# Quantised gated cross-attention followed by two mixture-of-experts feed-forward layers

A Trainium2 kernel in raw Bass, and a series of changes to it. Each change is traced through the code, then its result is given.

The kernel normalises sixteen tiles of tokens, projects queries, keys and values, runs attention over 256 (tile, head) pairs, and then runs two routed expert layers; outside attention, the ledger of per-engine semaphores, with further semaphores for the DMAs, orders the work. In attention the tensor engine interleaves three streams: score blocks for the row maxima in banks 0 to 2, score units for the exponentials in banks 3 to 6, and value sums in bank 7. The vector engine reduces the maxima and normalises finished tiles, the scalar engine takes exponentials into three `weight8` slots, the sync engine transposes them by DMA, and the pool engine makes biases and widens the weights into three `weight` slots. Counting semaphores such as `s_max`, `s_exp`, `s_turn`, `s_wide`, `s_val` and `s_ofree` order the streams. `LEAD` sets how many score blocks run ahead of the units, and `BEHIND` sets how many heads the value sums trail them.

## The inputs

The reference program's inputs, by name, type and shape:

~~~text
x: float32 [16, 128, 256]
ctx_2048: float32 [16, 128, 256]
g_xattn: float32 [2]
g_ffn: float32 [2]
L0_xattn_Wq: float32 [256, 256]
L0_xattn_bq: float32 [256]
L0_xattn_Wkv: float32 [256, 512]
L0_xattn_bkv: float32 [512]
L0_xattn_Wp: float32 [256, 256]
L0_xattn_bp: float32 [256]
L0_ffn_w_norm: float32 [256]
L0_ffn_w_router: float32 [256, 32]
L0_ffn_w_gate: float32 [32, 256, 176]
L0_ffn_w_up: float32 [32, 256, 176]
L0_ffn_w_down: float32 [32, 176, 256]
L0_ffn_sw_gate: float32 [256, 704]
L0_ffn_sw_up: float32 [256, 704]
L0_ffn_sw_down: float32 [704, 256]
L0_ffn_w_shared_gate: float32 [256, 1]
L1_xattn_time_decay: float32 [256]
L1_xattn_time_first: float32 [256]
L1_ffn_gate_w: float32 [256, 8]
L1_ffn_w_gate: float32 [8, 256, 176]
L1_ffn_w_up: float32 [8, 256, 176]
L1_ffn_w_down: float32 [8, 176, 256]
L1_ffn_sw_gate: float32 [256, 352]
L1_ffn_sw_up: float32 [256, 352]
L1_ffn_sw_down: float32 [352, 256]
~~~

## The kernel

This version passes the check below. Parts that the changes do not touch are left out, as marked.

~~~python
from contextlib import ExitStack, contextmanager
import numpy as np
import concourse.bass as bass
from concourse import mybir
ALU = mybir.AluOpType
ACT = mybir.ActivationFunctionType
AX = mybir.AxisListType
F32 = mybir.dt.float32
BF16 = mybir.dt.bfloat16
F16 = mybir.dt.float16
U8 = mybir.dt.uint8
U16 = mybir.dt.uint16
U32 = mybir.dt.uint32
ds = bass.ds
P = 128
ROUND = 12582912.0
LN_EPS = 1e-5
RMS_EPS = 1e-6
FAR = float(1 << 20)
class Mark:
    def __init__(self, name, rel, loop):
        self.name, self.rel, self.loop = name, rel, loop
class Loop:
    def __init__(self, number, i, n, per, start):
        self.number, self.i, self.n, self.per, self.start, self.open = number, i, n, per, start, True
class Ledger:
    HEAD_START = 1024
    def __init__(self, nc, ctx):
        self.nc = nc
        self.engines = {"pe": nc.tensor, "dve": nc.vector, "act": nc.scalar, "pool": nc.gpsimd, "sp": nc.sync}
        self.sem = {n: ctx.enter_context(nc.semaphore(f"finished_{n}")) for n in ("pe", "dve", "act", "pool")}
# ... lines 32 to 37 left out
    def done(self, name, instruction):
        self.count[name] += 1
        instruction.then_inc(self.sem[name], 1)
        return Mark(name, self.count[name], self.loop)
# ... lines 42 to 68 left out
    def run(self, name, after, build):
        self.wait(name, after)
        return self.done(name, build(self.engines[name]))
# ... lines 72 to 84 left out
    def meet(self):
        marks = [Mark(n, self.count[n], None) for n in self.sem]
        for waiter in self.engines:
            self.wait(waiter, marks)
def program(nc, a, out, stop=None):
    x, ctx_in = a["x"], a["ctx_2048"]
    B, T, C = x.shape
    NT = B
    NTOK = NT * T
    H = 16
    HD = C // H
    CK = C // P
    NPAIR = H // 2
    KB = 64
    E0, K0, F0 = a["L0_ffn_w_gate"].shape[0], 4, a["L0_ffn_w_gate"].shape[2]
    CAP = 128
# ... lines 101 to 103 left out
    FC = F0 // 2
    G = 4
    NG = NT // G
    assert T == P and F0 == F1 and CK == 2 and NTOK == 2048
    dispatched = nc.dram_tensor("dispatched_rows", [E0 * CAP, C], F32).ap()
    answered = nc.dram_tensor("answered_rows", [E0 * CAP, C], F32).ap()
    NBLOCKS1 = -(-(NTOK * K1 // P + E1) // 8) * 8
    dispatched1 = nc.dram_tensor("dispatched_rows_1", [NBLOCKS1 * P, C], F32).ap()
    answered1 = nc.dram_tensor("answered_rows_1", [NBLOCKS1 * P, C], F32).ap()
    ZEROED = (E0 * CAP + NBLOCKS1 * P) // 512
    with ExitStack() as whole:
        led = Ledger(nc, whole)
        def sem(name):
            return whole.enter_context(nc.semaphore(name))
        def dve(after, build):
            return led.run("dve", after, build)
        def act(after, build):
            return led.run("act", after, build)
        def pool(after, build):
            return led.run("pool", after, build)
        def buffers(stack):
            return lambda name, shape, dt=F32: stack.enter_context(nc.sbuf_tensor(name, shape, dt))
        sb = buffers(whole)
        bank = whole.enter_context(nc.psum_tensor("bank", [P, 8, 512], F32))
        def flat(b0, b1):
            return bank[:, b0:b1, :].rearrange("p b n -> p (b n)")
        def matmuls(after, groups):
            led.wait("pe", after)
            for dst, terms in groups:
                for n, (lhsT, rhs) in enumerate(terms):
                    mm = nc.tensor.matmul(dst, lhsT, rhs, start=(n == 0), stop=(n == len(terms) - 1))
            return led.done("pe", mm)
        def transposes(after, pairs, ident):
            led.wait("pe", after)
            for dst, src in pairs:
                mm = nc.tensor.transpose(dst, src, ident)
            return led.done("pe", mm)
        def previous_iteration(waiter, *names):
            for n in names:
                led.wait(waiter, [Mark(n, led.loop.per[n], led.loop)], back=1)
# ... lines 144 to 164 left out
        with ExitStack() as attention:
# ... lines 166 to 173 left out
            with ExitStack() as prepare:
# ... lines 175 to 189 left out
                def fetch_tokens(g):
                    nc.sync.dma_start(x_sb[:, g * G:(g + 1) * G, :], xr[:, g * G:(g + 1) * G, :]).then_inc(s_x[g], 16)
                    nc.scalar.dma_start(ctx_sb[:, g * G:(g + 1) * G, :], cr[:, g * G:(g + 1) * G, :]).then_inc(s_ctx[g], 16)
# ... lines 193 to 209 left out
                pool([], lambda e: e.memset(ones_row[:], 1.0))
                m_pad = [pool([], lambda e: e.memset(qrep[:, :, :, 3 * HD:KB], 0.0)),
                         pool([], lambda e: e.memset(ksplit[:, :, :, 3 * HD:KB], 0.0))]
                m_z = pool([], lambda e: e.memset(zeros[:], 0.0))
                led.wait("sp", [m_z])
                for rows in [dispatched[512 * r:512 * (r + 1), :] for r in range(E0 * CAP // 512)] + \
                            [dispatched1[512 * r:512 * (r + 1), :] for r in range(NBLOCKS1 * P // 512)]:
                    nc.sync.dma_start(rows.rearrange("(p f) c -> p (f c)", p=P), zeros[:]).then_inc(s_zero, 16)
                m_eps = dve([], lambda e: e.memset(eps_ln[:], LN_EPS))
                dve([], lambda e: e.memset(eps_rms[:], RMS_EPS))
                def tile_stats(t, ready):
                    return dve(ready, lambda e: e.bn_stats(stats[:, t, :], x_sb[:, t, :]))
                def layer_stats(m, t0=0, t1=NT):
                    led.wait("dve", [m])
                    for t in range(t0, t1):
                        m = dve([], lambda e: e.bn_aggr(mv[:, t, :], stats[:, t, :]))
                    m = act([m, m_eps], lambda e: e.activation(std[:, t0:t1], mv[:, t0:t1, 1], ACT.Sqrt, bias=eps_ln[:], scale=1.0))
                    m = dve([m], lambda e: e.reciprocal(rstd[:, t0:t1], std[:, t0:t1]))
                    return dve([m], lambda e: e.scalar_tensor_tensor(nmr[:, t0:t1], mv[:, t0:t1, 0], -1.0, rstd[:, t0:t1], ALU.mult, ALU.mult))
                def first_stats(t0, t1):
                    for t in range(t0, t1):
                        if t % G == 0:
                            nc.vector.wait_ge(s_x[t // G], 16)
                        m = tile_stats(t, [])
                    return layer_stats(m, t0, t1)
# ... lines 235 to 240 left out
                M = {}
                def turned_in(src, banks, after):
                    return transposes(after, [(flat(*banks)[:, (c * G + k) * P:(c * G + k + 1) * P], src[:, k, c * P:(c + 1) * P])
                                              for c in range(CK) for k in range(G)], ident[:])
                def project(m_in, srcT, w, c0, bias, banks):
                    return matmuls(m_in, [(flat(*banks)[:, k * C:(k + 1) * C],
                                           [(ones_row[:], bias[:])] + [(srcT[:, c, k * P:(k + 1) * P], w[:, c, c0:c0 + C]) for c in range(CK)])
                                          for k in range(G)])
                def inputs(g):
                    led.wait("dve", [M.get(("turn x", g - 1)), first_stats(0, G) if g == 0 else m_stats])
                    for k in range(G):
                        t = g * G + k
# ... lines 253 to 259 left out
                def q_products(g):
                    M["q product", g] = project([M["x turned", g], M.get(("q read", g - 1))], xnT, wq, 0, bq_row, (2, 4))
                def k_products(g):
                    cT = ctxT[:, :, g * G * P:(g + 1) * G * P]
                    M["k product", g] = project([M["c turned", g], M.get(("k read", g - 1))], cT, wkv, 0, bk_row, (4, 6))
                def v_products(g):
                    cT = ctxT[:, :, g * G * P:(g + 1) * G * P]
                    m = matmuls([], [(bank[:, c, :], [(wkv[:, k, C + c * P:C + (c + 1) * P], cT[:, k, :]) for k in range(CK)]) for c in range(CK)])
                    for c in range(CK):
                        M["v out", g] = act([m], lambda e: e.activation(vT[:, c, g * G * P:(g + 1) * G * P], bank[:, c, :], ACT.Identity,
                                                                        bias=bv[:, c:c + 1], scale=1.0))
                def value_maxima(g):
                    M["v max", g] = dve([M["v out", g]], lambda e: e.tensor_reduce(vmax[:, :, g], vT[:, :, g * G * P:(g + 1) * G * P], AX.X, ALU.max,
                                                                                   apply_absolute_value=True))
                def quantise(m_in, banks, premult, sc, rc, y):
                    src = flat(*banks).rearrange("p (t h d) -> p (t h) d", t=G, h=H)
                    m = dve([m_in], lambda e: e.tensor_reduce(rc, src, AX.X, ALU.max, apply_absolute_value=True))
                    m_s = dve([m], lambda e: e.tensor_scalar(sc, rc, premult / 127.0, 1e-8, ALU.mult, ALU.max))
                    m = dve([m_s], lambda e: e.reciprocal(rc, sc))
                    if premult != 1.0:
                        m = dve([m], lambda e: e.tensor_scalar(rc, rc, premult, None, ALU.mult))
                    m_y = dve([m], lambda e: e.tensor_tensor(y, src, rc.unsqueeze(2).broadcast_to([P, G * H, HD]), ALU.mult))
                    m = dve([m_y], lambda e: e.tensor_scalar(y, y, 127.0, -127.0, ALU.min, ALU.max))
                    return m_s, m_y, m
                def heads(buffer):
                    return buffer[:].rearrange("p t (h d) -> p (t h) d", h=H)
                def thirds(buffer, r):
                    return buffer[:, :, :, r * HD:(r + 1) * HD].rearrange("p t h d -> p (t h) d")
                def quantise_q(g):
                    sc = sq_all[:, g * G * H:(g + 1) * G * H]
                    m_s, M["q read", g], m = quantise(M["q product", g], (2, 4), 0.25, sc, small[:, 0, :], heads(y1))
                    pool([m_s], lambda e: e.tensor_scalar(nsq_all[:, g * G * H:(g + 1) * G * H], sc, -1.0, None, ALU.mult))
                    m = dve([m, M.get(("q thrice", g - 1))], lambda e: e.tensor_scalar(qint[:], y1[:], ROUND, -ROUND, ALU.add, ALU.add))
                    led.wait("act", [m, M.get(("q back", g - 1, 3))])
                    for r in range(3):
                        M["q thrice", g] = act([], lambda e: e.copy(thirds(qrep, r), heads(qint)))
                def quantise_k(g):
                    sc = small[:, 1, :]
                    _, M["k read", g], m = quantise(M["k product", g], (4, 6), 1.0, sc, small[:, 2, :], heads(y2))
                    m = dve([m], lambda e: e.tensor_scalar(y2[:], y2[:], ROUND, -ROUND, ALU.add, ALU.add))
                    m = dve([m], lambda e: e.tensor_tensor(heads(y2), heads(y2), sc.unsqueeze(2).broadcast_to([P, G * H, HD]), ALU.mult))
                    m = act([m, M.get(("k turn", g - 1, 3))], lambda e: e.copy(thirds(ksplit, 0), heads(y2)))
                    m = dve([m], lambda e: e.tensor_tensor(heads(y2), heads(y2), thirds(ksplit, 0), ALU.subtract))
                    m = act([m], lambda e: e.copy(thirds(ksplit, 1), heads(y2)))
                    M["k split", g] = dve([m], lambda e: e.tensor_tensor(thirds(ksplit, 2), heads(y2), thirds(ksplit, 1), ALU.subtract))
                def turn_back(what, g, m_in, src, put):
                    for k in range(G):
                        view = bank[:, 6 + k % 2, :].bitcast(BF16)
                        m = transposes([m_in, M.get("bank free %d" % (k % 2))],
                                       [(view[:, p * P:(p + 1) * P], src[:, k, 2 * p:2 * p + 2, :].rearrange("p h d -> p (h d)"))
                                        for p in range(NPAIR)], ident_b[:])
                        M[what + " turn", g, k] = m
                        M[what + " back", g, k] = M["bank free %d" % (k % 2)] = put(g, k, m, view.rearrange("p (a n) -> p a n", a=NPAIR))
                def put_q(g, k, m, view):
                    return act([m], lambda e: e.copy(qT_all[:, :, (g * G + k) * P:(g * G + k + 1) * P], view))
                def put_k(g, k, m, view):
                    first = g * G * P + (k // 2) * 2 * P + k % 2
                    return dve([m], lambda e: e.tensor_copy(kT[:, :, first:first + 2 * P - 1:2], view))
                inputs(0)
                m_stats = first_stats(G, NT)
# ... lines 320 to 340 left out
                m_tanh = act([], lambda e: e.activation(tgates[:], gates[:], ACT.Tanh))
                nc.vector.wait_ge(s_wp, 32)
                sv, rv = small[:, 0, 0:CK], small[:, 1, 0:CK]
                m = dve([], lambda e: e.tensor_reduce(sv, vmax[:], AX.X, ALU.max))
                m_sv = dve([m], lambda e: e.tensor_scalar(sv, sv, 1.0 / 127.0, 1e-8, ALU.mult, ALU.max))
                m = dve([m_sv], lambda e: e.reciprocal(rv, sv))
                vint = ctx_sb[:].rearrange("p t c -> p (t c)").bitcast(BF16)[:, 0:CK * NTOK].rearrange("p (c n) -> p c n", c=CK)
                for c in range(CK):
                    mc = dve([m], lambda e: e.tensor_scalar(vT[:, c, :], vT[:, c, :], rv[:, c:c + 1], 127.0, ALU.mult, ALU.min))
                    mc = dve([mc], lambda e: e.tensor_scalar(vT[:, c, :], vT[:, c, :], -127.0, ROUND, ALU.max, ALU.add))
                    mc = dve([mc], lambda e: e.tensor_scalar(vint[:, c, :], vT[:, c, :], -ROUND, None, ALU.add))
                    for b in range(2):
                        view = bank[:, 2 * c + b, :].bitcast(BF16)
                        mt = transposes([mc], [(view[:, k * P:(k + 1) * P], vint[:, c, (8 * b + k) * P:(8 * b + k + 1) * P]) for k in range(8)], ident_b[:])
                        act([mt], lambda e: e.copy(v_sb[:, 8 * b:8 * b + 8, c * P:(c + 1) * P], view.rearrange("p (k n) -> p k n", k=8)))
                    dve([m_sv], lambda e: e.tensor_scalar(wp[:, c, :], wp[:, c, :], sv[:, c:c + 1], None, ALU.mult))
                dve([m_tanh], lambda e: e.tensor_scalar(bp_all[:], bp_all[:], tgates[:, 0:1], None, ALU.mult))
                led.meet()
            attn = sa("attn", [P, NT, C])
            weight8 = sa("weight8", [P, 3, NTOK], U8)
            turned8 = sa("turned8", [P, 3, NTOK // 256, P], U16)
            weight = sa("weight", [P, 3, NTOK // 256, P, 2], BF16)
            query2 = sa("query2", [P, 2, H, P], BF16)
            NBLOCK = NTOK // 512
            NHEAD = NT * H
            NBLK = NHEAD * NBLOCK
            NUNIT = 2 * NHEAD
            top = sa("top", [P, NBLK])
            shift = sa("shift", [P, NHEAD])
            bias = sa("bias", [P, NHEAD])
            norm = sa("norm", [P, 2, H, 2])
            rnorm = sa("rnorm", [P, 2, H])
            LN255 = float(np.log(255.0))
            LEAD, BEHIND = 6 * NBLOCK, 5
            unit = [flat(3, 5), flat(5, 7)]
            s_blk, s_max = sem("score_blocks_for_maximum"), sem("maxima_taken")
            s_shift, s_scaled, s_bias = sem("group_maxima_joined"), sem("shifts_scaled"), sem("biases_ready")
            s_unit, s_exp = sem("score_units_ready"), sem("exponentials_finished")
            s_turn = [sem(f"weights_turned_{k}") for k in range(3)]
            s_wide, s_val = sem("weights_widened"), sem("head_values_summed")
            s_ofree, s_rn, s_rnv = sem("tile_outputs_taken"), sem("normalisers_added"), sem("normalisers_inverted")
            s_qz, s_q2 = sem("padded_queries_zeroed"), [sem(f"padded_queries_copied_{k}") for k in range(2)]
            m_bias = pool([], lambda e: e.tensor_tensor(x_sb[:], x_sb[:], bp_all[:].unsqueeze(1).broadcast_to([P, NT, C]), ALU.add))
            def half(n):
                return slice(KB * (n % 2), KB * (n % 2) + KB)
            def last_reduction(block):
                return 2 * (block // 3) + (1 if block % 3 == 2 else 0)
            NRED = last_reduction(NBLK - 1) + 1
            group_of = [(0, 2), (2, 2)] + [(n, 4) for n in range(4, NHEAD, 4)]
            group_end = {last_reduction(NBLOCK * (n0 + k) - 1): (n0, k) for n0, k in group_of}
            group_index = {n: i for i, (n0, k) in enumerate(group_of) for n in range(n0, n0 + k)}
            tile_end = {last_reduction(NBLOCK * (H * (t + 1) + BEHIND + 1) + LEAD): t for t in range(NT)}
            def fill_maxima(pe, block, count):
                for b in range(block, min(block + count, NBLK)):
                    j, k = divmod(b, 3)
                    if j > 0:
                        pe.wait_ge(s_max, 2 * j - 1 if k < 2 else 2 * j)
                    pair, kb, parity = b // (2 * NBLOCK), b % (2 * NBLOCK) // 2, b % 2
                    n = 2 * pair + parity
                    t, h = divmod(n, H)
                    if k == 2:
                        pe.wait_ge(s_q2[t % 2], 32 * (t // 2 + 1))
                        q, rows = query2[:, t % 2, h, :], slice(0, P)
                    else:
                        q, rows = qT_all[half(h), h // 2, t * P:(t + 1) * P], half(h)
                    pe.matmul(bank[:, k, :], q, kT[rows, h // 2, kb * 512:(kb + 1) * 512], start=True, stop=True).then_inc(s_blk, 1)
                return min(block + count, NBLK)
            def fill_unit(pe, u):
                if u >= NUNIT:
                    return u
                n, first = u // 2, u % 2 * 1024
                t, h = divmod(n, H)
                if u % (2 * H) == 0:
                    pe.wait_ge(s_q2[t % 2], 32 * (t // 2 + 1))
                if u >= 2:
                    pe.wait_ge(s_exp, u - 1)
                for v in range(2):
                    mm = pe.matmul(unit[u % 2][:, v * 512:(v + 1) * 512], query2[:, t % 2, h, :],
                                   kT[:, h // 2, first + v * 512:first + (v + 1) * 512], start=True, stop=True)
                mm.then_inc(s_unit, 1)
                return u + 1
            def sum_values(pe, step, count, u):
                for step in range(step, step + count):
                    m, r = divmod(step, NT)
                    t, h = divmod(m, H)
                    if m >= NHEAD or u < NUNIT and m + BEHIND + (2 if h == 0 else 1) > u // 2:
                        return step
                    if r == 0:
                        pe.wait_ge(s_wide, m + 1)
                        if h == 0 and t > 0:
                            pe.wait_ge(s_ofree, t)
                    mm = pe.matmul(bank[:, 7, h * HD:(h + 1) * HD], weight[:, m % 3, r // 2, :, r % 2], v_sb[:, r, h * HD:(h + 1) * HD],
                                   start=(r == 0), stop=(r == NT - 1))
                    if r == NT - 1:
                        mm.then_inc(s_val, 1)
                return step + 1
            def attention_tensor(pe):
                block, u, step = fill_maxima(pe, 0, LEAD), 0, 0
                while block < NBLK or u < NUNIT or step < NT * NHEAD:
                    block = fill_maxima(pe, block, 2)
                    u = fill_unit(pe, u)
                    block = fill_maxima(pe, block, 1)
                    step = sum_values(pe, step, 9, u)
                    block = fill_maxima(pe, block, 2)
                    u = fill_unit(pe, u)
                    block = fill_maxima(pe, block, 1)
                    step = sum_values(pe, step, 9, u)
                    u = fill_unit(pe, u)
                    step = sum_values(pe, step, 9, u)
            def attention_vector(ve):
                for r in range(max(max(tile_end), NRED) + 1):
                    if r < NRED:
                        first = 3 * (r // 2) + 2 * (r % 2)
                        count = min(2 if r % 2 == 0 else 1, NBLK - first)
                        ve.wait_ge(s_blk, first + count)
                        ve.tensor_reduce(top[:, first:first + count], bank[:, first % 3:first % 3 + count, :], AX.X, ALU.max).then_inc(s_max, 1)
                    if r - 1 in group_end:
                        n0, k = group_end[r - 1]
                        ve.wait_ge(s_max, r)
                        ve.tensor_reduce(shift[:, n0:n0 + k], top[:, NBLOCK * n0:NBLOCK * (n0 + k)].rearrange("p (a b c) -> p a c b", b=NBLOCK, c=2),
                                         AX.X, ALU.max).then_inc(s_shift, 1)
                    if r in tile_end:
                        t = tile_end[r]
                        ve.wait_ge(s_rn, t + 1)
                        ve.reciprocal(rnorm[:, t % 2, :], rnorm[:, t % 2, :]).then_inc(s_rnv, 1)
                        ve.wait_ge(s_rnv, t + 1)
                        ve.wait_ge(s_val, H * (t + 1))
                        ve.tensor_tensor(attn[:, t, :].rearrange("p (h d) -> p h d", h=H),
                                         bank[:, 7, 0:C].rearrange("p (h d) -> p h d", h=H),
                                         rnorm[:, t % 2, :].unsqueeze(2).broadcast_to([P, H, HD]), ALU.mult).then_inc(s_ofree, 1)
            def attention_scalar(ac):
                for n in range(NHEAD):
                    t, h = divmod(n, H)
                    ac.wait_ge(s_bias, group_index[n] + 1)
                    if n >= 3:
                        ac.wait_ge(s_turn[n % 3], 16 * (n // 3))
                    if h == 0 and t >= 2:
                        ac.wait_ge(s_rn, t - 1)
                    for u in range(2):
                        ac.wait_ge(s_unit, 2 * n + u + 1)
                        ac.activation(weight8[:, n % 3, u * 1024:(u + 1) * 1024], unit[u], ACT.Exp, bias=bias[:, n:n + 1],
                                      scale=sq_all[:, n:n + 1], accum_out=norm[:, t % 2, h, u:u + 1]).then_inc(s_exp, 1)
            def pad_queries(sp, t):
                for parity in range(2):
                    rows = slice(KB * parity, KB * parity + KB)
                    sp.dma_start(query2[rows, t % 2, parity:H:2, :], qT_all[rows, :, t * P:(t + 1) * P]).then_inc(s_q2[t % 2], 16)
            def attention_sync(sp):
                sp.wait_ge(s_qz, 1)
                pad_queries(sp, 0)
                for n in range(NHEAD):
                    t, h = divmod(n, H)
                    if h == 1 and t + 1 < NT:
                        if t > 0:
                            sp.wait_ge(s_max, last_reduction(NBLOCK * H * t - 1) + 1)
                            sp.wait_ge(s_exp, 2 * H * t)
                        pad_queries(sp, t + 1)
                    sp.wait_ge(s_exp, 2 * n + 2)
                    if n >= 3:
                        sp.wait_ge(s_wide, n - 2)
                    sp.dma_start_transpose(turned8[:, n % 3, :, :], weight8[:, n % 3, :].bitcast(U16)).then_inc(s_turn[n % 3], 16)
            def make_biases(po, i):
                n0, k = group_of[i]
                sh = shift[:, n0:n0 + k]
                po.wait_ge(s_shift, i + 1)
                po.tensor_tensor(sh, sh, nsq_all[:, n0:n0 + k], ALU.mult).then_inc(s_scaled, 1)
                po.wait_ge(s_scaled, i + 1)
                po.tensor_scalar(bias[:, n0:n0 + k], sh, LN255, None, ALU.add).then_inc(s_bias, 1)
            def attention_pool(po):
                po.memset(query2[:], 0.0).then_inc(s_qz, 1)
                for i in range(3):
                    make_biases(po, i)
                for n in range(NHEAD):
                    if n % 4 == 3 and n // 4 + 3 < len(group_of):
                        make_biases(po, n // 4 + 3)
                    po.wait_ge(s_turn[n % 3], 16 * (n // 3 + 1))
                    if n >= 3:
                        po.wait_ge(s_val, n - 2)
                    po.tensor_copy(weight[:, n % 3, :, :, :].rearrange("p c q two -> p (c q two)"),
                                   turned8[:, n % 3, :, :].rearrange("p c q -> p (c q)").bitcast(U8)).then_inc(s_wide, 1)
                    t, h = divmod(n, H)
                    if h == H - 1:
                        if t >= 2:
                            po.wait_ge(s_ofree, t - 1)
                        po.wait_ge(s_exp, 2 * (n + 1))
                        po.tensor_tensor(rnorm[:, t % 2, :], norm[:, t % 2, :, 0], norm[:, t % 2, :, 1], ALU.add).then_inc(s_rn, 1)
            attention_tensor(nc.tensor)
            attention_vector(nc.vector)
            attention_scalar(nc.scalar)
            attention_sync(nc.sync)
            attention_pool(nc.gpsimd)
            nc.vector.wait_ge(s_ofree, NT)
            nc.tensor.wait_ge(s_ofree, NT)
            nc.scalar.wait_ge(s_ofree, NT)
            led.meet()
            aT = sa("aT", [P, 2, CK, G * P])
            def turn_attention(g, free):
                m = transposes([free], [(flat(2 * (g % 2), 2 * (g % 2) + 2)[:, (c * G + k) * P:(c * G + k + 1) * P],
                                         attn[:, g * G + k, c * P:(c + 1) * P]) for c in range(CK) for k in range(G)], ident[:])
                return [act([m], lambda e: e.copy(aT[:, g % 2, 0, :], bank[:, 2 * (g % 2), :])),
                        dve([m], lambda e: e.tensor_copy(aT[:, g % 2, 1, :], bank[:, 2 * (g % 2) + 1, :]))]
            added = {}
            turned = {0: turn_attention(0, None)}
            for g in range(NG):
                out_banks = flat(4 + 2 * (g % 2), 6 + 2 * (g % 2))
                if g + 1 < NG:
                    turned[g + 1] = turn_attention(g + 1, product if g else None)
                product = matmuls(turned[g] + [added.get(g - 2)], [(out_banks[:, k * C:(k + 1) * C],
                                                                    [(aT[:, g % 2, c, k * P:(k + 1) * P], wp[:, c, :]) for c in range(CK)])
# ... lines 549 to 554 left out
            led.meet()
        def turn_and_route(make, rows, destT, w=None, n=0, logits=None):
            made = {g: make(g) for g in range(2)}
            read, copied = {}, {}
            for g in range(NG + 1):
                if g < NG:
                    b = 2 * (g % 2)
                    m = transposes([made[g]] + read.get(g - 2, []), [(flat(b, b + 2)[:, (c * G + k) * P:(c * G + k + 1) * P], rows[:, g * G + k, c * P:(c + 1) * P])
                                                                     for c in range(CK) for k in range(G)], ident[:])
                    read[g] = [act([m], lambda e: e.copy(destT[:, 0, g * G * P:(g + 1) * G * P], bank[:, b, :])),
                               dve([m], lambda e: e.tensor_copy(destT[:, 1, g * G * P:(g + 1) * G * P], bank[:, b + 1, :]))]
                    if g + 2 < NG:
                        made[g + 2] = make(g + 2)
                if w is not None and g > 0:
                    r = g - 1
                    m = matmuls(read[r] + [copied.get(r - 2)], [(bank[:, 4 + r % 2, k * n:(k + 1) * n],
# ... lines 571 to 573 left out
        def load(s, dst, src):
            nc.sync.dma_start(dst, src).then_inc(s, 16)
# ... lines 576 to 586 left out
        def nothing_read():
            return {("gate", 0): None, ("gate", 1): None, ("up", 0): None, ("up", 1): None, "hidden": None, "n": 0}
        def top_experts(sr, logits, E, K, tag, ready):
            pr = sr(tag + "pr", [P, NT, E])
            top8, idx8 = sr(tag + "top8", [P, NT, 8]), sr(tag + "idx8", [P, NT, 8], U32)
# ... lines 592 to 595 left out
            mi = pool([mi], lambda e: e.tensor_copy(iota_f[:], iota_i[:]))
            m = dve(ready, lambda e: e.tensor_reduce(r1[:], logits, AX.X, ALU.max))
            m = dve([m], lambda e: e.tensor_tensor(pr[:], logits, r1[:].unsqueeze(2).broadcast_to([P, NT, E]), ALU.subtract))
            m = act([m], lambda e: e.activation(pr[:], pr[:], ACT.Exp))
# ... lines 600 to 603 left out
            for t in range(NT):
                m = dve([], lambda e: e.max(top8[:, t, :], pr[:, t, :]))
            led.wait("dve", [m])
            for t in range(NT):
# ... lines 608 to 611 left out
            return top8, hot, m
        def route(tag, stack, logits, E, K, ready, capacity, dest, wts, owner=None, put=None):
            s = buffers(stack)
            before, every = s(tag + "before", [P, P], BF16), s(tag + "every", [P, P], BF16)
            mask, prefix = s(tag + "mask", [P, NT, E], BF16), s(tag + "prefix", [P, 2, NT, E], BF16)
            first, slot = s(tag + "first", [P, E]), s(tag + "slot", [P, NT, E])
            picked, destf = s(tag + "picked", [P, NT * K, E]), s(tag + "destf", [P, NT * K])
            mc = pool([], lambda e: e.memset(every[:], 1.0))
            mc = pool([mc], lambda e: e.affine_select(out=before[:], in_=every[:], compare_op=ALU.is_gt, fill=0.0, base=0,
                                                      pattern=[[1, P]], channel_multiplier=-1))
            top8, hot, m = top_experts(s, logits, E, K, tag, ready)
            hot4 = hot[:].rearrange("p (t k) e -> p t k e", k=K)
            with nc.allow_low_precision(reason="counts up to 16 are exact in bfloat16"):
# ... lines 625 to 639 left out
            if capacity is not None:
                first_i, far = s(tag + "first_i", [P, E], U32), s(tag + "far", [P, NT, E])
                mf = pool([], lambda e: e.iota(first_i[:], pattern=[[capacity, E]], base=0, channel_multiplier=0))
                mf = pool([mf], lambda e: e.tensor_copy(first[:], first_i[:]))
                m1 = dve([m], lambda e: e.tensor_scalar(far[:], place, float(capacity), FAR, ALU.is_ge, ALU.mult))
                m = dve([m, mf], lambda e: e.tensor_tensor(slot[:], place, first[:].unsqueeze(1).broadcast_to([P, NT, E]), ALU.add))
                m = dve([m, m1], lambda e: e.tensor_tensor(slot[:], slot[:], far[:], ALU.add))
            else:
                nblocks = owner.shape[1]
                blocks, upto, one = s(tag + "blocks", [P, E]), s(tag + "upto", [P, E]), s(tag + "one", [P, E])
# ... lines 650 to 656 left out
                mu = dve([mb, mo], lambda e: e.tensor_tensor_scan(upto[:], one[:], blocks[:], 0.0, ALU.mult, ALU.add))
                mf = dve([mu], lambda e: e.tensor_tensor(first[:], upto[:], blocks[:], ALU.subtract))
                mf = dve([mf], lambda e: e.tensor_scalar(first[:], first[:], float(P), None, ALU.mult))
                mp = dve([mu, mn], lambda e: e.tensor_tensor(past[:], upto[:].unsqueeze(1).broadcast_to([P, nblocks, E]),
                                                             num[:].unsqueeze(2).broadcast_to([P, nblocks, E]), ALU.is_le))
                mp = dve([mp], lambda e: e.tensor_reduce(own[:], past[:], AX.X, ALU.add))
                mp = dve([mp], lambda e: e.tensor_scalar(own[:], own[:], float(E - 1), None, ALU.min))
                dve([mp], lambda e: e.tensor_copy(owner, own[:]))
                m = dve([m, mf], lambda e: e.tensor_tensor(slot[:], place, first[:].unsqueeze(1).broadcast_to([P, NT, E]), ALU.add))
            m = dve([m], lambda e: e.tensor_tensor(picked[:].rearrange("p (t k) e -> p t k e", k=K), hot4,
                                                   slot[:].unsqueeze(2).broadcast_to([P, NT, K, E]), ALU.mult))
            m = dve([m], lambda e: e.tensor_reduce(destf[:], picked[:], AX.X, ALU.add))
            m_r = m
            m_d = dve([m], lambda e: e.tensor_copy((dest if put is None else put)[:].rearrange("p t k -> p (t k)"), destf[:]))
            if capacity is not None:
                dve([m_r], lambda e: e.tensor_scalar(dest[:].rearrange("p t k -> p (t k)"), destf[:], float(E * capacity - 1), None, ALU.min))
                m = dve([m], lambda e: e.scalar_tensor_tensor(wts[:], destf[:].rearrange("p (t k) -> p t k", k=K), float(E * capacity),
                                                              top8[:, :, 0:K], ALU.is_lt, ALU.mult))
            else:
                m = dve([], lambda e: e.tensor_copy(wts[:], top8[:, :, 0:K]))
            return m_d
        def dispatch(s_done, dest, K, rows, target, m_d):
            led.wait("pool", [m_d])
            for t in range(NT):
                for k in range(K):
                    nc.gpsimd.indirect_dma_start(out=target, out_offset=bass.IndirectOffsetOnAxis(ap=dest[:, t, k:k + 1], axis=0),
                                                 in_=rows[:, t, :], in_offset=None, bounds_check=target.shape[0] - 1,
                                                 oob_is_err=False).then_inc(s_done, 16)
# ... lines 685 to 699 left out
        def expert_blocks(tag, stack, nblocks, source, target, load_weights, weights):
# ... lines 701 to 723 left out
            with led.repeat(nblocks // TURN, **count) as i:
                m = {}
                def need(waiter, *steps):
                    for step, s in steps:
                        if s >= 0:
                            led.wait(waiter, [m[step, s]])
                        else:
                            engine, rel = place[step, s + TURN]
                            led.wait(waiter, [Mark(engine, rel, led.loop)], back=1)
                def fetch(s):
                    need("sp", ("answer", s - SLOTS))
                    load(s_ew[s % SLOTS], erow[:, s % SLOTS, :], source[ds((i * TURN + s) * P, P), :])
                    return 16 * (1 + load_weights(s % SLOTS, i * TURN + s, s_ew[s % SLOTS]))
                def rows(s):
                    n = fetched.pop(s)
                    nc.tensor.wait_ge(s_ew[s % SLOTS], n)
# ... lines 740 to 752 left out
                def turn(s):
                    need("pe", ("h", s), ("hT", s - 2))
                    m["turn", s] = transposes([], [(bank[0:FC, 4 + s % 2, c * P:(c + 1) * P], eh[:, s % 2, c * FC:(c + 1) * FC]) for c in range(2)], ident[:])
                    need("dve", ("turn", s), ("answer", s - 2))
                    m["hT", s] = dve([], lambda e: e.tensor_copy(ehT[:, s % 2, :, :].rearrange("p c n -> p (c n)"), bank[0:FC, 4 + s % 2, 0:2 * P]))
# ... lines 758 to 772 left out
        def combine(tag, stack, K, source, dest, wts, acc, tgate, shared, store=None):
# ... lines 774 to 776 left out
            for t in range(NT):
                for k in range(K):
                    nc.gpsimd.indirect_dma_start(out=got[:, t, k, :], out_offset=None, in_=source,
                                                 in_offset=bass.IndirectOffsetOnAxis(ap=dest[:, t, k:k + 1], axis=0),
                                                 bounds_check=source.shape[0] - 1, oob_is_err=False).then_inc(s_got[t], 16)
            def add(first, after=()):
                m = {}
                led.wait("dve", after)
# ... lines 785 to 807 left out
        with ExitStack() as ffn:
# ... lines 809 to 817 left out
            def shared0(i, before_acc=(), between=None):
                return shared_block(i, xT, lambda c, k: swg[:, k, c * P:(c + 1) * P], lambda c, k: swu[:, k, c * P:(c + 1) * P],
                                    lambda c: swd[:, c, :], WID0, hT, sil, acc, sgate, list(before_acc), between)
            with ExitStack() as routing:
# ... lines 822 to 833 left out
                m = [pool([], lambda e: e.memset(swg[:, :, FS0:], 0.0)), pool([], lambda e: e.memset(swu[:, :, FS0:], 0.0)),
                     pool([], lambda e: e.memset(swd[:, NW0 - 1, :], 0.0))]
                led.wait("sp", m)
                load(s_wf, swg[:, :, 0:FS0], a["L0_ffn_sw_gate"].rearrange("(c p) n -> p c n", p=P))
                load(s_wf, swu[:, :, 0:FS0], a["L0_ffn_sw_up"].rearrange("(c p) n -> p c n", p=P))
# ... lines 839 to 850 left out
                def scaled(g):
                    for t in range(g * G, (g + 1) * G):
                        m = dve([], lambda e: e.scalar_tensor_tensor(rows0[:, t, :], acc[:, t, :], rinv[:, t:t + 1], wn[:], ALU.mult, ALU.mult))
                    return m
# ... lines 855 to 875 left out
                def load_expert(s, e, signal):
                    load(signal, wgu[:, s, :, 0, :], a["L0_ffn_w_gate"][e].rearrange("(c p) n -> p c n", p=P))
                    load(signal, wgu[:, s, :, 1, :], a["L0_ffn_w_up"][e].rearrange("(c p) n -> p c n", p=P))
                    load(signal, wdn[:, s, :, :], a["L0_ffn_w_down"][e].rearrange("(c p) n -> p c n", p=FC))
                    return 3
# ... lines 881 to 883 left out
            with ExitStack() as combining:
                last_stats = combine("c0_", combining, K0, answered, dest, wts, acc, tgates[:, 2:3], shared0)
                led.meet()
        def normalised(rows, m_stats):
            led.wait("dve", [m_stats])
            def make(g):
                for t in range(g * G, (g + 1) * G):
                    m = dve([], lambda e: e.tensor_scalar(rows[:, t, :], x_sb[:, t, :], rstd[:, t:t + 1], nmr[:, t:t + 1], ALU.mult, ALU.add))
                return m
            return make
# ... lines 894 to 957 left out
        with ExitStack() as ffn1:
# ... lines 959 to 968 left out
            def shared1(i, before_acc=(), between=None):
                return shared_block(i, xT1, lambda c, k: v1g[:, k, c * P:c * P + WID1[c]], lambda c, k: v1u[:, k, c * P:c * P + WID1[c]],
                                    lambda c: v1d[0:WID1[c], c, :], WID1, hT1, sil1, acc1, None, list(before_acc), between)
            with ExitStack() as routing1:
# ... lines 973 to 980 left out
                for e in range(E1):
                    load(s_w1, w1gu[:, e, :, 0:F1], a["L1_ffn_w_gate"][e].rearrange("(c p) n -> p c n", p=P))
                    load(s_w1, w1gu[:, e, :, F1:], a["L1_ffn_w_up"][e].rearrange("(c p) n -> p c n", p=P))
                    load(s_w1, w1d[:, e, :, :], a["L1_ffn_w_down"][e].rearrange("(c p) n -> p c n", p=FC))
                nc.tensor.wait_ge(s_v1, 16 * (3 + len(WID1)))
                m_stats = layer_stats(last_stats)
                turn_and_route(normalised(rows1, m_stats), rows1, xT1, w1r, E1, logits1)
# ... lines 988 to 998 left out
            with ExitStack() as experts1:
                nc.tensor.wait_ge(s_w1, 16 * 3 * E1)
                expert_of = {}
                def weights1(s, block):
                    if s not in expert_of or expert_of[s][0] is not led.loop or expert_of[s][2] == 2:
                        expert_of[s] = [led.loop, nc.tensor.value_load(owner[0:1, ds(block, 1)], min_val=0, max_val=E1 - 1), 0]
                    expert_of[s][2] += 1
                    r = expert_of[s][1]
                    return lambda k: w1gu[:, r, k, :], lambda c: w1d[:, r, c, :]
                expert_blocks("x1_", experts1, NBLOCKS1, dispatched1, answered1, lambda s, block, signal: 0, weights1)
                led.meet()
                def store(t, m):
                    led.wait("sp", [m])
                    nc.sync.dma_start(outr[:, t:t + G, :], x_sb[:, t:t + G, :]).then_inc(s_out, 16)
                combine("c1_", experts1, K1, answered1, dest1, wts1, acc1, tgates[:, 3:4], shared1, store)
                nc.sync.wait_ge(s_out, 16 * NG)
                led.meet()
def kernel(**inputs):
# ... lines 1017 to 1021 left out
    for name, value in inputs.items():
        arrays[f"in_{name}"] = _np.ascontiguousarray(value)
        args[name] = nc.dram_tensor(f"in_{name}", arrays[f"in_{name}"].shape, mybir.dt.from_np(arrays[f"in_{name}"].dtype),
                                    kind="ExternalInput").ap()
    result = nc.dram_tensor("result", inputs["x"].shape, F32, kind="ExternalOutput").ap()
# ... lines 1027 to 1029 left out
~~~

## The check

Each version is built for the chip and then run in the instruction-level simulator with its race detector on. The run must end, and the outputs must be finite and agree with the reference within bounds. A version can fail by a data race (a PSUM bank conflict among them), a semaphore race, a deadlock, NaN or inf, wrong values, a read of memory that it has not written, or a refusal by the build. The simulator fills memory that was never written with NaN and refuses most reads of bytes that still belong to an earlier tile.

## Change 1, to the kernel above

~~~diff
--- before.py
+++ after.py
@@ -371,7 +371,7 @@
             norm = sa("norm", [P, 2, H, 2])
             rnorm = sa("rnorm", [P, 2, H])
             LN255 = float(np.log(255.0))
-            LEAD, BEHIND = 6 * NBLOCK, 5
+            LEAD, BEHIND = 7 * NBLOCK, 5
             unit = [flat(3, 5), flat(5, 7)]
             s_blk, s_max = sem("score_blocks_for_maximum"), sem("maxima_taken")
             s_shift, s_scaled, s_bias = sem("group_maxima_joined"), sem("shifts_scaled"), sem("biases_ready")
@@ -389,7 +389,7 @@
             group_of = [(0, 2), (2, 2)] + [(n, 4) for n in range(4, NHEAD, 4)]
             group_end = {last_reduction(NBLOCK * (n0 + k) - 1): (n0, k) for n0, k in group_of}
             group_index = {n: i for i, (n0, k) in enumerate(group_of) for n in range(n0, n0 + k)}
-            tile_end = {last_reduction(NBLOCK * (H * (t + 1) + BEHIND + 1) + LEAD): t for t in range(NT)}
+            tile_end = {last_reduction(NBLOCK * (H * (t + 1) + BEHIND + 2) + LEAD): t for t in range(NT)}
             def fill_maxima(pe, block, count):
                 for b in range(block, min(block + count, NBLK)):
                     j, k = divmod(b, 3)
@@ -398,12 +398,8 @@
                     pair, kb, parity = b // (2 * NBLOCK), b % (2 * NBLOCK) // 2, b % 2
                     n = 2 * pair + parity
                     t, h = divmod(n, H)
-                    if k == 2:
-                        pe.wait_ge(s_q2[t % 2], 32 * (t // 2 + 1))
-                        q, rows = query2[:, t % 2, h, :], slice(0, P)
-                    else:
-                        q, rows = qT_all[half(h), h // 2, t * P:(t + 1) * P], half(h)
-                    pe.matmul(bank[:, k, :], q, kT[rows, h // 2, kb * 512:(kb + 1) * 512], start=True, stop=True).then_inc(s_blk, 1)
+                    pe.matmul(bank[:, b % 3, :], qT_all[half(h), h // 2, t * P:(t + 1) * P], kT[half(h), h // 2, kb * 512:(kb + 1) * 512],
+                              start=True, stop=True).then_inc(s_blk, 1)
                 return min(block + count, NBLK)
             def fill_unit(pe, u):
                 if u >= NUNIT:
@@ -420,33 +416,33 @@
                 mm.then_inc(s_unit, 1)
                 return u + 1
             def sum_values(pe, step, count, u):
-                for step in range(step, step + count):
+                ready = NT * (u // 2 - BEHIND if u < NUNIT else NHEAD)
+                for step in range(step, max(step, min(step + count, ready))):
                     m, r = divmod(step, NT)
                     t, h = divmod(m, H)
-                    if m >= NHEAD or u < NUNIT and m + BEHIND + (2 if h == 0 else 1) > u // 2:
-                        return step
                     if r == 0:
                         pe.wait_ge(s_wide, m + 1)
-                        if h == 0 and t > 0:
-                            pe.wait_ge(s_ofree, t)
-                    mm = pe.matmul(bank[:, 7, h * HD:(h + 1) * HD], weight[:, m % 3, r // 2, :, r % 2], v_sb[:, r, h * HD:(h + 1) * HD],
-                                   start=(r == 0), stop=(r == NT - 1))
+                        if h == 0 and t > 1:
+                            pe.wait_ge(s_ofree, t - 1)
+                    o = bank[:, 7, t % 2 * C + h * HD:t % 2 * C + (h + 1) * HD]
+                    mm = pe.matmul(o, weight[:, m % 3, r // 2, :, r % 2], v_sb[:, r, h * HD:(h + 1) * HD], start=(r == 0), stop=(r == NT - 1))
                     if r == NT - 1:
                         mm.then_inc(s_val, 1)
-                return step + 1
+                    step += 1
+                return step
             def attention_tensor(pe):
                 block, u, step = fill_maxima(pe, 0, LEAD), 0, 0
                 while block < NBLK or u < NUNIT or step < NT * NHEAD:
                     block = fill_maxima(pe, block, 2)
                     u = fill_unit(pe, u)
                     block = fill_maxima(pe, block, 1)
-                    step = sum_values(pe, step, 9, u)
+                    step = sum_values(pe, step, 8, u)
                     block = fill_maxima(pe, block, 2)
                     u = fill_unit(pe, u)
                     block = fill_maxima(pe, block, 1)
-                    step = sum_values(pe, step, 9, u)
+                    step = sum_values(pe, step, 8, u)
                     u = fill_unit(pe, u)
-                    step = sum_values(pe, step, 9, u)
+                    step = sum_values(pe, step, 8, u)
             def attention_vector(ve):
                 for r in range(max(max(tile_end), NRED) + 1):
                     if r < NRED:
@@ -466,7 +462,7 @@
                         ve.wait_ge(s_rnv, t + 1)
                         ve.wait_ge(s_val, H * (t + 1))
                         ve.tensor_tensor(attn[:, t, :].rearrange("p (h d) -> p h d", h=H),
-                                         bank[:, 7, 0:C].rearrange("p (h d) -> p h d", h=H),
+                                         bank[:, 7, t % 2 * C:(t % 2 + 1) * C].rearrange("p (h d) -> p h d", h=H),
                                          rnorm[:, t % 2, :].unsqueeze(2).broadcast_to([P, H, HD]), ALU.mult).then_inc(s_ofree, 1)
             def attention_scalar(ac):
                 for n in range(NHEAD):
@@ -490,9 +486,7 @@
                 for n in range(NHEAD):
                     t, h = divmod(n, H)
                     if h == 1 and t + 1 < NT:
-                        if t > 0:
-                            sp.wait_ge(s_max, last_reduction(NBLOCK * H * t - 1) + 1)
-                            sp.wait_ge(s_exp, 2 * H * t)
+                        sp.wait_ge(s_exp, 2 * H * t)
                         pad_queries(sp, t + 1)
                     sp.wait_ge(s_exp, 2 * n + 2)
                     if n >= 3:
@@ -510,7 +504,7 @@
                 for i in range(3):
                     make_biases(po, i)
                 for n in range(NHEAD):
-                    if n % 4 == 3 and n // 4 + 3 < len(group_of):
+                    if n % 4 == 1 and n // 4 + 3 < len(group_of):
                         make_biases(po, n // 4 + 3)
                     po.wait_ge(s_turn[n % 3], 16 * (n // 3 + 1))
                     if n >= 3:
~~~

The change raises `LEAD`, feeds every `fill_maxima` matmul from `qT_all`, alternates tile outputs between two halves of `bank[:, 7]`, moves `tile_end` and `make_biases`, and drops an `s_max` wait. Two things are to be checked: whether `sum_values` writing one half of `bank[:, 7]` is safe beside the vector engine's read of the other, and whether each `tile_end` wait on `s_val` can be met before `fill_maxima` blocks on `s_max`.

`sum_values` puts tile t in columns from `t % 2 * C` of bank 7, and its only direct hold on the reader is `if h == 0 and t > 1:` with `pe.wait_ge(s_ofree, t - 1)`. Tile 1 so waits for no `s_ofree`; its heads 16, 17 and 18 start at u = 44, 46 and 48. For tile 0 the vector engine reaches `tile_end` at block 4 * 23 + 28 = 120, reduction 80, which needs `s_blk` at 122. Block 121 is issued between the calls at u = 46 and 47, and 81 reductions let the tensor engine go on through block 124, past the calls at u = 47 and 48.

Those calls write columns 272 to 303 while `ve.tensor_tensor` reads columns 0 to 255, with no wait between them. The Trainium skill's page "PSUM — Partial Sum Buffer" counts disjoint columns of one bank and quadrant as a collision, and colliding reads return wrong data.

The `s_val` wait itself is met: the last head of tile t ends at u = 32(t + 1) + 11, with no more than 64(t + 1) + 52 blocks issued, ahead of block 64(t + 1) + 56.

Verdict: it fails with a data race.

Result: the version failed with a data race.

~~~text
PsumBankConflict: PSUM bank conflict (core 0): DVE READ(bank) and the earlier PE WRITE(bank) both use PSUM bank 7, partitions 0-31, and nothing orders them: the earlier instruction is PE instruction #980 and engine DVE is only synchronized with PE instructions through #958. Two engines may not access one 2048-byte PSUM bank within the same 32-partition quadrant at the same time, reads included and whether or not their bytes overlap (here partitions 0-127 on PE and 0-127 on DVE): the bank is one single-ported RAM per partition and the hardware does not arbitrate. On trn2 the NEFF runs to completion and NRT reports TRAINIUM_NC_ERROR_TYPE_PSUM_COLLISION (NRT_EXEC_COMPLETED_WITH_ERR, code 1004), a colliding read can return corrupted data and a colliding Activation or DVE write is mostly dropped; measured for every pairing of a PE write, an Activation read or write and a DVE read or write in one block, clean across quadrants and across banks. Order the two with a semaphore wait, or put them on different banks. (neuron-cc's scheduler fences such pairs, in a pass concourse does not run; Tile serializes the accesses to each PSUM bank.)
[cut]
~~~

## Change 2, to the kernel above

~~~diff
--- before.py
+++ after.py
@@ -371,7 +371,7 @@
             norm = sa("norm", [P, 2, H, 2])
             rnorm = sa("rnorm", [P, 2, H])
             LN255 = float(np.log(255.0))
-            LEAD, BEHIND = 6 * NBLOCK, 5
+            LEAD, BEHIND = 7 * NBLOCK, 5
             unit = [flat(3, 5), flat(5, 7)]
             s_blk, s_max = sem("score_blocks_for_maximum"), sem("maxima_taken")
             s_shift, s_scaled, s_bias = sem("group_maxima_joined"), sem("shifts_scaled"), sem("biases_ready")
@@ -398,12 +398,8 @@
                     pair, kb, parity = b // (2 * NBLOCK), b % (2 * NBLOCK) // 2, b % 2
                     n = 2 * pair + parity
                     t, h = divmod(n, H)
-                    if k == 2:
-                        pe.wait_ge(s_q2[t % 2], 32 * (t // 2 + 1))
-                        q, rows = query2[:, t % 2, h, :], slice(0, P)
-                    else:
-                        q, rows = qT_all[half(h), h // 2, t * P:(t + 1) * P], half(h)
-                    pe.matmul(bank[:, k, :], q, kT[rows, h // 2, kb * 512:(kb + 1) * 512], start=True, stop=True).then_inc(s_blk, 1)
+                    pe.matmul(bank[:, b % 3, :], qT_all[half(h), h // 2, t * P:(t + 1) * P], kT[half(h), h // 2, kb * 512:(kb + 1) * 512],
+                              start=True, stop=True).then_inc(s_blk, 1)
                 return min(block + count, NBLK)
             def fill_unit(pe, u):
                 if u >= NUNIT:
@@ -490,9 +486,7 @@
                 for n in range(NHEAD):
                     t, h = divmod(n, H)
                     if h == 1 and t + 1 < NT:
-                        if t > 0:
-                            sp.wait_ge(s_max, last_reduction(NBLOCK * H * t - 1) + 1)
-                            sp.wait_ge(s_exp, 2 * H * t)
+                        sp.wait_ge(s_exp, 2 * H * t)
                         pad_queries(sp, t + 1)
                     sp.wait_ge(s_exp, 2 * n + 2)
                     if n >= 3:
@@ -510,7 +504,7 @@
                 for i in range(3):
                     make_biases(po, i)
                 for n in range(NHEAD):
-                    if n % 4 == 3 and n // 4 + 3 < len(group_of):
+                    if n % 4 == 1 and n // 4 + 3 < len(group_of):
                         make_biases(po, n // 4 + 3)
                     po.wait_ge(s_turn[n % 3], 16 * (n // 3 + 1))
                     if n >= 3:
~~~

The change raises `LEAD` to seven heads of blocks, feeds every `fill_maxima` matmul from `qT_all`, drops the `s_max` wait before `pad_queries`, and calls `make_biases` two heads earlier. Two things are to be checked: whether each `tile_end` wait on `s_val` can be met before `fill_maxima` blocks on `s_max`, and whether the earlier `s_shift` wait can be met without any `s_wide` increment that the pool engine still owes.

Each loop trip adds six blocks and three units, so a `sum_values` call at u units has 28 + 2u to 28 + 2u + 2 blocks issued. A tile's first head starts at u = 32t + 14. Sixteen calls of nine then do 144 steps, all that is ready, and from there two calls finish each head. The last head, ready at u = 32(t + 1) + 10, ends one call later, with block indices no higher than 64(t + 1) + 51. `tile_end` stands at block 4(16(t + 1) + 6) + 28 = 64(t + 1) + 52, so its sums are issued before that block.

At n = 4a + 1 the pool engine has widened 4a + 1 heads and waits for group a + 3, whose join needs no more than 16a + 50 blocks. The missing `s_wide` first stops head 4a + 1, at u = 8a + 14, when 16a + 56 blocks are out. Its 4a + 1 increments allow transposes through head 4a + 3 and exponentials through 4a + 6, so `s_exp` reaches 8a + 14, where those units need 8a + 12.

`query2` is now read only by `fill_unit`, and `s_exp` at 2 * H * t covers those reads.

Verdict: it passes the check.

Result: the version passed the check.

## Change 3, to the kernel above

~~~diff
--- before.py
+++ after.py
@@ -475,7 +475,7 @@
                     if n >= 3:
                         ac.wait_ge(s_turn[n % 3], 16 * (n // 3))
                     if h == 0 and t >= 2:
-                        ac.wait_ge(s_rn, t - 1)
+                        ac.wait_ge(s_ofree, t - 1)
                     for u in range(2):
                         ac.wait_ge(s_unit, 2 * n + u + 1)
                         ac.activation(weight8[:, n % 3, u * 1024:(u + 1) * 1024], unit[u], ACT.Exp, bias=bias[:, n:n + 1],
~~~

The change makes `attention_scalar` wait on `s_ofree` instead of `s_rn`, with the same count, before it starts a tile from the third on. Two things are to be checked: whether `s_ofree` at `t - 1` can be reached without any exponential of tile `t`, and whether that count implies that the pool engine has finished reading the `norm[:, t % 2]` values about to be overwritten.

`s_ofree` reaches t - 1 when the vector engine normalises tile t - 2. Its `tile_end` block is 4(16(t - 1) + 6) + 24 = 64t - 16, and that reduction needs no more than 64t - 14 blocks, which are issued by u = 32t - 19. The tile's last head, 16t - 17, is summed by u = 32t - 21, and widening it needs `s_exp` at 32t - 32. The pool's add for that tile waits for the same count, and the last bias group made before it needs no more than 64t - 30 blocks. The heads below 16t supply `s_exp` up to 32t, which lets units through 32t + 1 be issued. No exponential of tile t is asked for.

`norm[:, t % 2]` was last filled for tile t - 2. The pool's `tensor_tensor` reads both its columns and raises `s_rn` to t - 1; the Trainium skill's page "GPSIMD Engine Reference" has completion require all eight cores. For that tile the vector engine passes `ve.wait_ge(s_rn, t + 1)`, here the count t - 1, before the reciprocal and before the `tensor_tensor` that raises `s_ofree`. The new wait therefore implies the old one.

Verdict: it passes the check.

Result: the version passed the check.

## Change 4, on top of change 2

~~~diff
--- before.py
+++ after.py
@@ -440,9 +440,9 @@
                     block = fill_maxima(pe, block, 2)
                     u = fill_unit(pe, u)
                     block = fill_maxima(pe, block, 1)
-                    step = sum_values(pe, step, 9, u)
+                    step = sum_values(pe, step, 8, u)
                     u = fill_unit(pe, u)
-                    step = sum_values(pe, step, 9, u)
+                    step = sum_values(pe, step, 8, u)
             def attention_vector(ve):
                 for r in range(max(max(tile_end), NRED) + 1):
                     if r < NRED:
~~~

The change lowers the count passed to the second and third `sum_values` calls in the `attention_tensor` loop from nine steps to eight, leaving the first at nine. Two things are to be checked: whether `sum_values` still completes each tile's `s_val` count before `fill_maxima` blocks on the `s_max` that follows `tile_end`, and whether its lag stays within what the three-slot `weight` ring allows before `fill_unit` blocks on `s_exp`.

A tile's first head starts at u = 32t + 14, and each loop trip now offers 9 + 8 + 8 = 25 steps. The 30 calls through u = 32(t + 1) + 11 do 250 steps, and the next call completes the tile's 256. By then no more than 28 + 2u + 2 = 64(t + 1) + 54 blocks are issued, indices up to 64(t + 1) + 53. `tile_end` follows the reduction of block X = 64(t + 1) + 52. That reduction's `s_max` admits blocks through X + 4, X + 3 or X + 3 as X % 3 is 0, 1 or 2, so the tensor engine reaches the last sum before it blocks.

Unit u waits for `s_exp` at u - 1, hence for the exponentials of head n = u // 2 - 1. These wait for transpose n - 3, that for `s_wide` at n - 5, and widening head n - 6 for `s_val` at n - 8 = u // 2 - 9. At u = 32t + 14 + c this asks for 16(c // 2 - 2) steps of tile t, no more than 8c - 32, while 8(c + 1) are done until the tile is full. Forty steps remain to spare.

Verdict: it passes the check.

Result: the version passed the check.

## Change 5, on top of change 4

~~~diff
--- before.py
+++ after.py
@@ -436,13 +436,13 @@
                     block = fill_maxima(pe, block, 2)
                     u = fill_unit(pe, u)
                     block = fill_maxima(pe, block, 1)
-                    step = sum_values(pe, step, 9, u)
+                    step = sum_values(pe, step, 8, u)
                     block = fill_maxima(pe, block, 2)
                     u = fill_unit(pe, u)
                     block = fill_maxima(pe, block, 1)
-                    step = sum_values(pe, step, 8, u)
+                    step = sum_values(pe, step, 9, u)
                     u = fill_unit(pe, u)
-                    step = sum_values(pe, step, 8, u)
+                    step = sum_values(pe, step, 9, u)
             def attention_vector(ve):
                 for r in range(max(max(tile_end), NRED) + 1):
                     if r < NRED:
~~~

The change passes eight steps to the first `sum_values` call in the `attention_tensor` loop and nine to the second and third, where the counts were nine, eight and eight. Two things are to be checked: whether each tile's `s_val` count is complete before `fill_maxima` blocks on the `s_max` that follows `tile_end`, and whether every `s_wide` wait in `sum_values` can be met from units already issued.

The three calls of a trip now offer 8, 9 and 9 steps, so any two successive calls offer 17 or 18 against the 16 of one head. A tile's first head starts at u = 32t + 14, one head behind what is ready. The 28 calls through u = 32t + 41 offer 242 steps or more against 240 ready, so the lag is gone by then. The last head is ready at u = 32(t + 1) + 10 and ends one call later, with no more than 28 + 2u + 2 = 64(t + 1) + 52 blocks issued. `tile_end` stands at block index 64(t + 1) + 52, the next one, so `s_max` has not held the sums back.

Head m's wait for `s_wide` at m + 1 needs its transpose, which needs `s_exp` at 2m + 2; `sum_values` admits m only at u of 2m + 12 or more, or once all the units are issued. Widening m needs `s_val` at m - 2, from sums already issued. The bias groups the pool makes first, through n = 4a + 1 with 4a + 1 no greater than m, need up to 16a + 50 blocks, no more than 4m + 46, where 28 + 2u gives 4m + 52.

Verdict: it passes the check.

Result: the version passed the check.
